# A change to a kernel

A Trainium2 kernel in Tile for eight cores. Each change is traced through the code before it is run; then its result is given, and at the end why.

## The inputs

From the reference program:

~~~python
kernel_name = 'mk_seq_preln_d1_jaxref_r4_8b9ab8'
~~~

The reference program's inputs, by name, type and shape, before any split over the cores:

~~~text
L0_attn_x: bfloat16 [2, 1024, 512]
L0_attn_Wq: bfloat16 [512, 64]
L0_attn_Wk: bfloat16 [512, 64]
L0_attn_Wv: bfloat16 [512, 128]
L0_attn_Wo: bfloat16 [128, 512]
L0_attn_Wb: bfloat16 [512, 64]
L0_attn_bb: bfloat16 [64]
L0_attn_Wd: bfloat16 [512, 64]
L0_attn_bd: bfloat16 [64]
L0_ffn_w1: bfloat16 [1408, 512]
L0_ffn_w2: bfloat16 [1408, 512]
L0_ffn_w3: bfloat16 [512, 1408]
~~~

## The kernel

This version passes the check below.

~~~python
import numpy as np
import ml_dtypes
from concourse import mybir
import concourse.bass as bass
from concourse.libnrt import PhysicalAddress, get_dma_mask_from_physical, logical_to_physical_core_id
A = mybir.AluOpType
F = mybir.ActivationFunctionType
ET = mybir.EngineType
BF = mybir.dt.bfloat16
F32 = mybir.dt.float32
F16 = mybir.dt.float16
I16 = mybir.dt.int16
U16 = mybir.dt.uint16
ALL8 = ("core_a", "core_b", "hbm")
EPS_LN = 1e-5
EPS_Q = 1e-8
NW = 1408 * 512
LEV = [64, 32, 16, 8, 4]
NLEV = len(LEV)
NCOL = 9
def input_shard_spec():
    return {
        "L0_attn_x": ("core_a", ("core_b", "hbm"), None),
        "L0_ffn_w1": (ALL8, None),
        "L0_ffn_w2": (ALL8, None),
        "L0_ffn_w3": (ALL8, None),
    }
def _tables():
    C = 128
    r = np.arange(C)[:, None]
    t = np.arange(C)[None, :]
    M = np.zeros((C, NCOL + 1, C), np.float32)
    M[:, 0] = -1.0 * (r <= t)
    for i, b in enumerate(LEV):
        mid = t // (2 * b) * 2 * b + b
        M[:, 1 + i] = -1.0 * np.where(t < mid, (r > t) & (r < mid), (r >= mid) & (r <= t))
    for j in range(3):
        M[:, 6 + j] = -1.0 * ((r <= t) & (r > 4 * (t // 4) + j))
    M[:, 9] = -1.0 * (r > t)
    mask = np.zeros((C, 3, C), np.float32)
    s = np.arange(C)[:, None]
    mask[:, 0] = (s // 4 == t // 4) & (s <= t)
    for i, b in ((1, 4), (2, 8)):
        mask[:, i] = (s // (2 * b) == t // (2 * b)) & (s % (2 * b) < b) & (t % (2 * b) >= b)
    return M.reshape(C, -1), mask.reshape(C, -1)
def kernel(tc, ins, outs):
    nc = tc.nc
    out = outs[0]
    G8 = [list(range(8))]
    x = ins["L0_attn_x"]
    M_np, mask_np = _tables()
    mt_d = nc.inline_tensor(M_np.astype(np.float16), name="mt")
    mk_d = nc.inline_tensor(mask_np.astype(np.float16), name="mk")
    id_d = nc.inline_tensor(np.eye(128, dtype=np.float32).astype(ml_dtypes.bfloat16), name="ident")
    cm_np = np.zeros((8, 128, 5), np.float32)
    for c in range(8):
        m = [1.0 if j < c % 4 else 0.0 for j in range(3)]
        cm_np[c, :] = [1 - m[1], 1 - m[2], m[0], m[1], m[2]]
    cm_d = nc.inline_tensor(cm_np, name="coremask")
    v, s, pe, gp, sy = nc.vector, nc.scalar, nc.tensor, nc.gpsimd, nc.sync
    with tc.sbuf_pool(name="sb", bufs=1) as sb, tc.psum_pool(name="ps", bufs=1) as ps:
        def T(shape, dt, name):
            return sb.tile(shape, dt, name=name)
        def P(tag, shape=None, dt=F32, name=None):
            return ps.tile(shape or [128, 512], dt, name=name or tag, tag=tag)
        MP = [(0, 2), (2, 6), (6, 8), (8, 11)]
        KP = [(0, 6), (6, 9), (9, 11)]
        gall = T([128, 8, 4], F32, "gall")
        sall = T([128, 8, 130], BF, "sall")
        w12all = [T([128, 8, (b - a) * 128], BF, f"w12all{i}") for i, (a, b) in enumerate(MP)]
        w3all = [T([128, 8, (b - a) * 64], BF, f"w3all{i}") for i, (a, b) in enumerate(KP)]
        land = [T([128, 8, 512], BF, "land0"), T([128, 8, 256], BF, "land1"), T([128, 8, 256], BF, "land2")]
        shared = [gall, sall] + w12all + w3all + land
        with tc.collective(replica_groups=G8, shared_outs=[t[:] for t in shared], sems=15) as cc, \
                tc.manual_schedule(engines={ET.PE, ET.Activation, ET.DVE, ET.SP, ET.Pool}):
            sem = iter(cc.sems)
            def bcast(dst, src):
                h = next(sem)
                inc = cc.remote_dma_broadcast_einops(dst[:], src, remote_sem=h, repeat="R p f -> S p R f")
                cc.wait_inc(h, inc, acquire=[dst[:]])
            s.preload_act_table_set("natural_log_exp_and_others")
            x_sb = T([128, 2, 512], BF, "x_sb")
            W3 = T([128, 3, 4, 64], BF, "W3")
            Wv = T([128, 4, 128], BF, "Wv")
            Wq = T([128, 4, 64], BF, "Wq")
            stage = T([128, 4, 64], BF, "stage_wb")
            v4 = lambda nm: ins[nm][:, :].rearrange("(p a) k -> p a k", a=4)
            w12 = [T([88, 2, 512], BF, f"w{i}s") for i in (1, 2)]
            w3s = T([128, 1408], BF, "w3s")
            Mt = T([128, 1280], F16, "Mt")
            mk = T([128, 384], F16, "mk")
            wo = T([128, 512], BF, "wo")
            cm = T([128, 5], F32, "cm")
            ident = T([128, 128], BF, "ident_sb")
            brow = T([128, 128], BF, "brow")
            bst = T([1, 64], BF, "bst")
            bdc = T([128, 1], BF, "bdc")
            top = T([128, 128], BF, "top")
            sy.dma_start(out=x_sb[:, 0, :], in_=x[0, 0:128, :])
            sy.dma_start(out=stage[:], in_=v4("L0_attn_Wb"))
            sy.dma_start(out=x_sb[:, 1, :], in_=x[0, 128:256, :])
            sy.dma_start(out=W3[:, 1], in_=v4("L0_attn_Wd"))
            sy.dma_start(out=W3[:, 2], in_=v4("L0_attn_Wk"))
            for i, nm in enumerate(("L0_ffn_w1", "L0_ffn_w2")):
                sy.dma_start(out=w12[i][:], in_=ins[nm][:, :].rearrange("(j p) d -> p j d", j=2))
            sy.dma_start(out=Wv[:], in_=v4("L0_attn_Wv"))
            sy.dma_start(out=w3s[0:64], in_=ins["L0_ffn_w3"][:, :])
            sy.dma_start(out=Mt[:], in_=mt_d[:, :])
            sy.dma_start(out=Wq[:], in_=v4("L0_attn_Wq"))
            sy.dma_start(out=wo[:], in_=ins["L0_attn_Wo"][:, :])
            pid_sp = sy.partition_id()
            sy.dma_start(out=cm[:], in_=cm_d[bass.ds(pid_sp, 1), :, :].rearrange("o p f -> (o p) f"))
            gp.dma_start(out=ident[:], in_=id_d[:, :])
            gp.dma_start(out=bst[:], in_=ins["L0_attn_bb"][:].rearrange("(o k) -> o k", o=1))
            gp.memset(brow[:], 0.0)
            gp.dma_start(out=brow[0:1, 64:128], in_=ins["L0_attn_bd"][:].rearrange("(o k) -> o k", o=1))
            gp.memset(top[:], 0.0)
            gp.memset(top[0:1, :], 1.0)
            ones = T([128, 128], BF, "ones")
            gp.memset(ones[:], 1.0)
            onesf = T([128, 128], F32, "onesf")
            gp.memset(onesf[:], 1.0)
            neg = T([128, 128], F16, "neg")
            gp.memset(neg[:], -1.0)
            gp.tensor_scalar(out=brow[0:1, 0:64], in0=bst[:], scalar1=-1.0, scalar2=None, op0=A.mult)
            for c in range(2):
                gp.dma_start(out=bdc[c * 64:(c + 1) * 64, :], in_=ins["L0_attn_bd"][:].rearrange("(k o) -> k o", o=1))
            kz = T([128, 516], BF, "kz")
            gp.memset(kz[:], 0.0)
            tl = T([128, 2], F32, "tl")
            gp.memset(tl[:], 1.0)
            gp.dma_start(out=mk[:], in_=mk_d[:, :])
            gp.dma_start(out=w3s[64:128, 0:1402], in_=ins["L0_ffn_w3"][:, 6:1408])
            bdf = T([128, 1], F32, "bdf")
            gp.tensor_copy(bdf[:], bdc[:])
            wom = T([128, 1], F32, "wom")
            woj = T([128, 512], F32, "woj")
            src, o, n = wo, 0, 256
            while n >= 32:
                gp.tensor_tensor(out=woj[:, o:o + n], in0=src[:, 0:n], in1=src[:, n:2 * n], op=A.add)
                src, o, n = woj[:, o:o + n], o + n, n // 2
            dmy = T([128, 128], BF, "dmy")
            v.memset(dmy[:], 0.0)
            epst = T([128, 1], F32, "epst")
            v.memset(epst[:], EPS_LN)
            gpart = T([128, 4], F32, "gpart")
            v.memset(gpart[:], 0.0)
            s_send = T([128, 130], BF, "s_send")
            v.memset(s_send[:, 128:130], 0.0)
            pid_v = v.partition_id()
            base_v = (pid_v // 4) * 4
            s.activation(W3[:, 0], stage[:], F.Copy, scale=-1.0)
            def fill(dst, n):
                for _ in range(n):
                    pe.matmul(dst[:, 0:128], lhsT=dmy[:], rhs=dmy[:], start=True, stop=True)
            fill(P("b4", name="DM"), 37)
            def stats(src, tag):
                st = T([128, 6], F32, "st" + tag)
                v.bn_stats(st[:], src)
                mv = T([128, 2], F32, "mv" + tag)
                return lambda: (v.bn_aggr(mv[:], st[:]), mv)[1]
            def rstd(mv, tag):
                lv = T([128, 1], F32, "lv" + tag)
                s.activation(lv[:], mv[:, 1:2], F.Ln, bias=epst[:])
                rs = T([128, 1], F32, "rs" + tag)
                s.activation(rs[:], lv[:], F.Exp, scale=-0.5)
                return rs
            xT = T([128, 4, 256], BF, "xT")
            hx = T([128, 2, 512], BF, "hx")
            tpx = [P("b3", [128, 4, 128], BF, "tpx0"), P("b7", [128, 4, 128], BF, "tpx1")]
            TM = [P(f"b{c}", name=f"TM{c}") for c in range(2)]
            KM = P("b4", name="KM")
            V = P("b2", name="V")
            def xpose(c):
                for a in range(4):
                    pe.transpose(tpx[c][:, a, :], hx[:, c, :].rearrange("p (d a) -> p a d", a=4)[:, a, :], ident[:])
            def proj(c):
                cs = slice(c * 128, (c + 1) * 128)
                for a in range(4):
                    pe.matmul(TM[c][:, 0:192], lhsT=xT[:, a, cs], rhs=W3[:, :, a, :], start=(a == 0), stop=False)
                pe.matmul(TM[c][:, 0:128], lhsT=top[:], rhs=brow[:], start=False, stop=True)
            def projv(c):
                cs = slice(c * 128, (c + 1) * 128)
                for a in range(4):
                    pe.matmul(V[:, c * 128:(c + 1) * 128], lhsT=xT[:, a, cs], rhs=Wv[:, a, :], start=(a == 0), stop=(a == 3))
            def projk(c, g, w):
                cs = slice(c * 128, (c + 1) * 128)
                o = (QP if g == 0 else V if g == 1 else KM)[c * 64:(c + 1) * 64, g * 128:(g + 1) * 128]
                for a in range(4):
                    pe.matmul(o, lhsT=w[:, a, :], rhs=xT[:, a, cs], start=(a == 0), stop=(a == 3))
            def apply(dst, src, mv, rs):
                v.tensor_scalar(out=dst, in0=src, scalar1=mv[:, 0:1], scalar2=rs[:], op0=A.subtract, op1=A.mult)
            ab = T([88, 2, 1024], BF, "ab")
            ab3 = T([64, 1408], BF, "ab3")
            def absw(dst, src):
                v.tensor_scalar(out=dst.bitcast(U16), in0=src.bitcast(U16), scalar1=0x7FFF, scalar2=None, op0=A.bitwise_and)
            raw12 = T([128, 1408], BF, "raw12")
            tpw = {}
            def wpose(i, mm=(0, 11)):
                if i < 2:
                    tp = tpw[i] = P(f"b{5 + i}", [128, 4, 176], BF, f"tpw{i}")
                    for k in range(4):
                        for j in range(2):
                            pe.transpose(tp[:, k, j * 88:(j + 1) * 88], w12[i][:, j, k * 128:(k + 1) * 128], ident[0:88, 0:88])
                else:
                    if 2 not in tpw:
                        tpw[2] = P("b6", [128, 11, 64], BF, "tpw3")
                    tp = tpw[2]
                    for m in range(*mm):
                        if m < 5:
                            pe.transpose(tp[:, m::6, :], w3s[:, m:1408:11], ident[:])
                        else:
                            pe.transpose(tp[:, 5, :], w3s[0:64, 5:1408:11], ident[0:64, 0:64])
            def wevac(i, p, f):
                a, b = MP[p]
                o = raw12[:, a * 128:b * 128].rearrange("p (q m w k) -> p w k q m", q=16, w=2, k=4)[:, i]
                f(o, tpw[i][:].rearrange("p k (q m) -> p k q m", m=11)[:, :, :, a:b])
            e = T([128, 2, 128], F32, "e")
            u = T([128, 2, 128], F32, "u")
            l = T([128, 2, 128], F32, "l")
            L = T([128, 2, 64], F16, "L")
            Lf = L[:].rearrange("p c k -> p (c k)")
            dtm = T([128, 2, 64], F32, "dtm")
            dk = T([128, 2, 64], F32, "dk")
            vsb = T([128, 2, 128], BF, "vsb")
            ek = T([128, 128], F32, "ek")
            uk = T([128, 128], F32, "uk")
            lk = T([128, 128], F32, "lk")
            def sp_u(dst, src):
                v.tensor_scalar(out=dst, in0=src, scalar1=1e18, scalar2=1.0, op0=A.min, op1=A.add)
            def sp_L(c):
                v.scalar_tensor_tensor(out=L[:, c], in0=TM[c][:, 0:64], scalar=6.0e4, in1=l[:, c, 0:64], op0=A.min, op1=A.max)
            def sp_d(c):
                v.tensor_tensor(out=dtm[:, c], in0=TM[c][:, 64:128], in1=l[:, c, 64:128], op=A.max)
            f0 = stats(x_sb[:, 0], "a0")
            mv0 = f0()
            f1 = stats(x_sb[:, 1], "a1")
            rs0 = rstd(mv0, "a0")
            mv1 = f1()
            rs1 = rstd(mv1, "a1")
            xc = T([128, 2, 512], BF, "xc")
            def centre(c, mv):
                v.tensor_scalar(out=xc[:, c], in0=x_sb[:, c], scalar1=mv[:, 0:1], scalar2=None, op0=A.subtract)
            apply(hx[:, 0], x_sb[:, 0], mv0, rs0)
            centre(0, mv0)
            xpose(0)
            wpose(0)
            apply(hx[:, 1], x_sb[:, 1], mv1, rs1)
            xpose(1)
            wpose(1)
            absw(ab[:, 0], w12[0][:].rearrange("p j d -> p (j d)"))
            s.copy(xT[:, :, 0:128], tpx[0][:])
            absw(ab[:, 1], w12[1][:].rearrange("p j d -> p (j d)"))
            GP = P("b3", name="GP")
            def magsum(i):
                src, n, k1 = (ab[:, i], 88, 8) if i < 2 else (ab3, 64, 11)
                for k in range(k1):
                    pe.matmul(GP[:, i:i + 1], lhsT=src[:, k * 128:(k + 1) * 128], rhs=ones[0:n, 0:1], start=(k == 0), stop=(k == k1 - 1))
            v.tensor_copy(xT[:, :, 128:256], tpx[1][:])
            proj(0)
            proj(1)
            for p in range(4):
                wevac(0, p, s.copy)
            wevac(1, 0, s.copy)
            absw(ab3[:], w3s[0:64])
            centre(1, mv1)
            s.activation(e[:, 0], TM[0][:, 0:128], F.Exp)
            s.activation(e[:, 1], TM[1][:, 0:128], F.Exp)
            projv(0)
            projv(1)
            sp_u(u[:, 0], e[:, 0])
            s.activation(l[:, 0], u[:, 0], F.Ln)
            sp_u(u[:, 1], e[:, 1])
            s.activation(l[:, 1], u[:, 1], F.Ln)
            for c in range(2):
                projk(c, 2, W3[:, 1])
            sp_L(0)
            sp_L(1)
            s.copy(vsb[:], V[:, 0:256].rearrange("p (c d) -> p c d", c=2))
            s.activation(ek[:], KM[:, 256:384], F.Exp, bias=bdf[:])
            wevac(1, 1, s.copy)
            magsum(0)
            magsum(1)
            sp_d(0)
            sp_d(1)
            for c in range(2):
                v.tensor_tensor(out=dk[:, c], in0=TM[c][:, 128:192], in1=dtm[:, c], op=A.mult)
            YT = {}
            def centred_x(c, h):
                b = (("b2", "b6") if c else ("b4", "b1"))[h]
                YT.setdefault(c, {})[h] = P(b, [128, 2, 128], F32, f"YT{c}{b}")
                for a in (2 * h, 2 * h + 1):
                    pe.matmul(YT[c][a // 2][:, a % 2], lhsT=xc[:, c, a * 128:(a + 1) * 128], rhs=ident[:], start=(a % 2 == 0), stop=False)
            sfx = Mt[:, 1152:1280]
            SU = P("b7", name="SU")
            pe.matmul(SU[:, 64:128], lhsT=sfx, rhs=L[:, 1, :], start=True, stop=True)
            pe.matmul(SU[:, 128:192], lhsT=sfx, rhs=L[:, 0, :], start=True, stop=True)
            pe.matmul(SU[:, 0:64], lhsT=sfx, rhs=L[:, 0, :], start=True, stop=False)
            pe.matmul(SU[:, 0:64], lhsT=neg[:], rhs=L[:, 1, :], start=False, stop=True)
            for h in range(2):
                hs = slice(h * 64, h * 64 + 64)
                pe.matmul(SU[hs, 192:193], lhsT=L[:, 0, :], rhs=neg[:, 0:1], start=True, stop=False)
                pe.matmul(SU[hs, 192:193], lhsT=L[:, 1, :], rhs=neg[:, 0:1], start=False, stop=True)
            pe.matmul(SU[64:128, 193:194], lhsT=L[:, 0, :], rhs=neg[:, 0:1], start=True, stop=True)
            DA = P("b5", name="DA")
            pe.matmul(DA[:], lhsT=Lf, rhs=Mt[:, 512:1024], start=True, stop=True)
            magsum(2)
            es = T([128, 192], F32, "es")
            s.activation(es[:], SU[:, 0:192], F.Exp)
            s.activation(s_send[:, 128:129], SU[:, 192:193], F.Exp)
            s.activation(tl[64:128, 0:1], SU[64:128, 193:194], F.Exp)
            sp_u(uk[:], ek[:])
            wevac(1, 2, v.tensor_copy)
            ks = T([128, 192], BF, "ks")
            v.tensor_tensor(out=ks[:, 0:128], in0=es[:, 0:128], in1=dk[:].rearrange("p c k -> p (c k)"), op=A.mult)
            v.tensor_tensor(out=ks[:, 128:192], in0=es[:, 128:192], in1=dk[:, 0], op=A.mult)
            s.activation(lk[:], uk[:], F.Ln)
            E = T([128, NCOL, 128], BF, "E")
            Ef = E[:].rearrange("p n t -> p (n t)")
            s.activation(Ef[:, 512:1024], DA[:], F.Exp)
            v.tensor_copy(gpart[:, 0:3], GP[:, 0:3])
            bcast(gall, gpart[:])
            dkm = T([128, 128], F32, "dkm")
            dkb = T([128, 128], BF, "dkb")
            v.scalar_tensor_tensor(out=dkm[:], in0=KM[:, 256:384], scalar=bdf[:], in1=lk[:], op0=A.add, op1=A.max)
            for c in range(2):
                projk(c, 1, W3[:, 2])
            ST = P("b1", name="ST")
            for h in range(2):
                hs = slice(h * 64, h * 64 + 64)
                for c in range(2):
                    pe.matmul(ST[hs, 0:128], lhsT=ks[:, c * 64:(c + 1) * 64], rhs=vsb[:, c, :], start=(c == 0), stop=(c == 1))
            pe.matmul(ST[64:128, 128:256], lhsT=ks[:, 128:192], rhs=vsb[:, 0, :], start=True, stop=True)
            QP = P("b3", name="QP")
            for c in range(2):
                projk(c, 0, Wq)
            qb = T([128, 128], BF, "qb")
            S0 = T([128, 128], BF, "S0")
            v.tensor_copy(s_send[:, 0:128], ST[:, 0:128])
            wevac(1, 3, s.copy)
            s.activation(woj[:, 480:512], woj[:, 448:480], F.Copy, scale=-1.0 / 512, accum_out=wom[:])
            s.copy(qb[:], QP[:, 0:128])
            GD = P("b7", name="GD")
            pe.matmul(GD[:, 128:256], lhsT=Lf, rhs=Mt[:, 1024:1152], start=True, stop=True)
            DB = P("b0", name="DB")
            pe.matmul(DB[:], lhsT=Lf, rhs=Mt[:, 0:512], start=True, stop=True)
            s.activation(Ef[:, 1024:1152], GD[:, 128:256], F.Exp)
            s.copy(S0[64:128], ST[64:128, 128:256])
            s.activation(Ef[:, 0:512], DB[:], F.Exp)
            v.tensor_tensor(out=dkb[:], in0=V[:, 128:256], in1=dkm[:], op=A.mult)
            v.tensor_copy(kz[:].rearrange("p (j s) -> p j s", s=129)[:, :, 0:128:4], dkb[:].rearrange("p (t j) -> p j t", j=4))
            centred_x(0, 0)
            centred_x(1, 0)
            GA = P("b3", name="GA")[:, 0:32]
            woc = T([128, 512], BF, "woc")
            s.activation(woc[:], wo[:], F.Identity, bias=wom[:])
            pe.matmul(GA, lhsT=onesf[:], rhs=gall[:].rearrange("p r f -> p (r f)"), start=True, stop=True)
            centred_x(0, 1)
            bcast(sall, s_send[:])
            gam = T([128, 4], F32, "gam")
            inv = T([128, 4], F32, "inv")
            raw3 = T([128, 704], BF, "raw3")
            SC, OT = {}, {}
            for c in range(2):
                SC[c] = P("b3" if c else "b5", name=f"SC{c}")
            SD = [P("b0" if c else "b7", name=f"SD{c}") for c in range(2)]
            Q = T([128, NCOL, 128], BF, "Q")
            K = T([128, NLEV, 128], BF, "K")
            def qmul(a, b):
                v.tensor_tensor(out=Q[:, a:b], in0=E[:, a:b], in1=qb[:].unsqueeze(1).to_broadcast([128, b - a, 128]), op=A.mult)
            def kmul(a, b):
                v.tensor_tensor(out=K[:, a:b], in0=E[:, 1 + a:1 + b], in1=dkb[:].unsqueeze(1).to_broadcast([128, b - a, 128]), op=A.mult)
            cp = T([128, 3], F32, "cp")
            gp.tensor_scalar(out=cp[:], in0=cm[:, 2:5], scalar1=tl[:, 0:1], scalar2=None, op0=A.mult)
            gp.tensor_tensor(out=Q[:, 8], in0=E[:, 8], in1=qb[:], op=A.mult)
            gp.tensor_tensor(out=Q[:, 0], in0=E[:, 0], in1=qb[:], op=A.mult)
            qmul(4, 8)
            kmul(3, 5)
            v.tensor_reduce(out=gam[:], in_=GA.rearrange("p (r f) -> p f r", r=8), axis=mybir.AxisListType.X, op=A.add)
            qmul(1, 4)
            v.tensor_scalar(out=inv[:], in0=gam[:], scalar1=1.0 / NW, scalar2=EPS_Q, op0=A.mult, op1=A.add)
            kmul(0, 3)
            tt = T([128, 2], F32, "tt")
            cw = T([128, 2], F32, "cw")
            Qw = T([128, 3, 128], BF, "Qw")
            v.tensor_tensor(out=tt[:], in0=sall[:, bass.ds(base_v + 1, 2), 128], in1=cm[:, 0:2], op=A.max)
            v.reciprocal(inv[:], inv[:])
            v.tensor_scalar(out=cw[:], in0=cp[:, 0:2], scalar1=tt[:, 1:2], scalar2=None, op0=A.mult)
            q12 = T([128, 176, 2, 4], I16, "q12")
            q3 = T([128, 704], I16, "q3")
            s12 = T([128, 1408], BF, "s12")
            s3 = T([128, 704], BF, "s3")
            r12 = raw12[:].rearrange("p (i w k) -> p i w k", w=2, k=4)
            q12f = q12[:].rearrange("p i w k -> p (i w k)")
            am = T([128, 2, 512], BF, "am")
            def score_a():
                for j in range(4):
                    for c in range(2):
                        rows = slice(c * 64, (c + 1) * 64)
                        rhs = qb[rows, :] if j == 3 else Q[rows, 6 + j, :]
                        pe.matmul(SC[c][:, 0:128], lhsT=kz[rows, j * 128:(j + 1) * 128], rhs=rhs, start=(j == 0), stop=(j == 3))
                for i, li in ((1, 4), (2, 3)):
                    for c in range(2):
                        rows = slice(c * 64, (c + 1) * 64)
                        pe.matmul(SC[c][:, i * 128:(i + 1) * 128], lhsT=K[rows, li, :], rhs=Q[rows, 1 + li, :], start=True, stop=True)
            def score_b():
                for li in range(3):
                    b = LEV[li]
                    for p0 in range(0, 128, 2 * b):
                        for c in range(2):
                            rows = slice(c * 64, (c + 1) * 64)
                            pe.matmul(SD[c][p0:p0 + b, p0 + b:p0 + 2 * b], lhsT=K[rows, li, p0:p0 + b], rhs=Q[rows, 1 + li, p0 + b:p0 + 2 * b], start=True, stop=True)
            def attend(c):
                for i in range(4):
                    pe.matmul(OT[c][:, 0:128], lhsT=vsb[:, c, :], rhs=am[:, c, i * 128:(i + 1) * 128], start=(c == 0 and i == 0), stop=(c == 1 and i == 3))
            def incoming():
                pe.matmul(OT[1][:, 0:128], lhsT=S0[64:128], rhs=Q[64:128, 0, :], start=True, stop=False)
                for j in (2, 1, 0):
                    for c in range(2):
                        rows = slice(c * 64, (c + 1) * 64)
                        pe.matmul(OT[c][:, 0:128], lhsT=Sl[rows, j, :], rhs=Qw[rows, j], start=False, stop=(c == 0 and j == 0))
            oT = T([128, 256], BF, "oT")
            yT = T([128, 2, 4, 128], BF, "yT")
            sq = T([128, 2, 4, 128], BF, "sq")
            rb = T([128, 2, 128], F32, "rb")
            rl = T([128, 2, 128], F32, "rl")
            x2T = T([128, 2, 4, 128], BF, "x2T")
            SS = {}
            def centred_o(c):
                for a in range(4):
                    pe.matmul(YT[c][a // 2][:, a % 2], lhsT=woc[:, a * 128:(a + 1) * 128], rhs=oT[:, c * 128:(c + 1) * 128], start=False, stop=(a % 2 == 1))
            def sq_out(c, h):
                s.activation(sq[:, c, 2 * h:2 * h + 2], YT[c][h][:], F.Square)
                v.tensor_copy(yT[:, c, 2 - 2 * h:4 - 2 * h], YT[c][1 - h][:])
            def sumsq(c, aa=(0, 4)):
                if c not in SS:
                    SS[c] = P("b3", [128, 128], F32, f"SS{c}")
                for a in range(*aa):
                    pe.matmul(SS[c][:], lhsT=ones[:], rhs=sq[:, c, a], start=(a == 0), stop=(a == 3))
            def rstd_y(c):
                s.activation(rl[:, c], SS[c][:], F.Ln, scale=1.0 / 512, bias=epst[:])
                s.activation(rb[:, c], rl[:, c], F.Exp, scale=-0.5)
            def scale_y(c):
                v.tensor_tensor(out=x2T[:, c], in0=yT[:, c], in1=rb[:, c].unsqueeze(1).to_broadcast([128, 4, 128]), op=A.mult)
            def quant_v(p):
                a, b = MP[p][0] * 16, MP[p][1] * 16
                for w in range(2):
                    v.tensor_scalar(out=q12[:, a:b, w, :], in0=r12[:, a:b, w, :], scalar1=inv[:, w:w + 1], scalar2=1.0, op0=A.mult, op1=A.min)
                quant_b(p)
            def quant_a(p):
                a, b = MP[p][0] * 16, MP[p][1] * 16
                gp.tensor_scalar(out=q12[:, a:b, 0, :], in0=r12[:, a:b, 0, :], scalar1=inv[:, 0:1], scalar2=None, op0=A.mult)
                s.activation(q12[:, a:b, 1, :], r12[:, a:b, 1, :], F.Copy, scale=inv[:, 1:2])
            def quant_b(p):
                a, b = MP[p][0] * 128, MP[p][1] * 128
                v.tensor_scalar(out=s12[:, a:b], in0=q12f[:, a:b], scalar1=1.0, scalar2=-1.0, op0=A.min, op1=A.max)
                bcast(w12all[p], s12[:, a:b])
            s.activation(Qw[:, 2], Q[:, 0], F.Copy, scale=cp[:, 2:3])
            quant_a(0)
            gp.tensor_scalar(out=Qw[:, 0], in0=Q[:, 0], scalar1=cw[:, 0:1], scalar2=tt[:, 0:1], op0=A.mult, op1=A.mult)
            s.activation(Qw[:, 1], Q[:, 0], F.Copy, scale=cw[:, 1:2])
            score_a()
            wpose(2, (0, 2))
            for c in range(2):
                fill(SD[c], 1)
            score_b()
            wpose(2, (2, 6))
            Sl = T([128, 3, 128], BF, "Sl")
            v.tensor_tensor(out=am[:, 0, 0:384], in0=SC[0][:, 0:384], in1=mk[:], op=A.mult)
            for c in range(2):
                s.copy(am[:, c, 384:512], SD[c][:, 0:128])
            quant_b(0)
            s.copy(raw3[:], tpw[2][:].rearrange("p m h -> p (m h)"))
            v.tensor_copy(Sl[:], sall[:, bass.ds(base_v, 3), 0:128])
            v.tensor_tensor(out=am[:, 1, 0:384], in0=SC[1][:, 0:384], in1=mk[:], op=A.mult)
            OT[0] = P("b5", name="OT0")
            OT[1] = P("b0", name="OT1")
            attend(0)
            incoming()
            s.copy(oT[:, 0:128], OT[0][:, 0:128])
            quant_v(1)
            attend(1)
            centred_o(0)
            centred_x(1, 1)
            s.copy(oT[:, 128:256], OT[1][:, 0:128])
            sq_out(0, 0)
            sq_out(0, 1)
            centred_o(1)
            sumsq(0, (0, 2))
            sq_out(1, 0)
            sq_out(1, 1)
            hid = T([128, 2, 11, 128], BF, "hid")
            GR = [(0, 2), (2, 4), (4, 6), (6, 8), (8, 10), (10, 11)]
            XB = [4, 1, 5, 6, 2]
            xn = [0]
            def up(c, g, raw=False, mid=None):
                m0, m1 = GR[g]
                n = m1 - m0
                X = P(f"b{XB[xn[0] % 5]}", [128, 2, 2, 128], F32, f"X{c}_{g}")
                xn[0] += 1
                for w in range(2):
                    for m in range(m0, m1):
                        pi = [i for i, (a, b) in enumerate(MP) if a <= m < b][0]
                        st8 = (MP[pi][1] - MP[pi][0]) * 8
                        wv = w12all[pi][:].rearrange("p r f -> p (r f)").rearrange("p (c s) -> p s c", s=st8)
                        if mid and (w, m) == (0, m0 + 1):
                            mid()
                        for k in range(4):
                            pe.matmul(X[:, w, m - m0, :], lhsT=wv[:, (m - MP[pi][0]) * 8 + w * 4 + k, :], rhs=(yT if raw else x2T)[:, c, k, :], start=(k == 0), stop=(k == 3))
                return X
            def gate(c, g, X, raw=False):
                m0, m1 = GR[g]
                n = m1 - m0
                sg = sb.tile([128, 2, 128], F32, name="sg", tag="sg", bufs=3)
                s.activation(sg[:, 0:n], X[:, 0, 0:n], F.Sigmoid)
                (gp if raw else v).tensor_tensor(out=hid[:, c, m0:m1, :], in0=X[:, 1, 0:n], in1=sg[:, 0:n], op=A.mult)
            def scaled(c, X):
                Xs = sb.tile([128, 2, 2, 128], F32, name="Xs", tag="Xs", bufs=4)
                v.tensor_tensor(out=Xs[:], in0=X[:], in1=rb[:, c].unsqueeze(1).unsqueeze(1).to_broadcast([128, 2, 2, 128]), op=A.mult)
                return Xs
            def zinit(c, d0, d1, b):
                Z[c, d0] = P(b, name=f"Z{c}{d0}")
                pe.matmul(Z[c, d0][:, d0 * 64:d1 * 64], lhsT=oT[:, c * 128:(c + 1) * 128], rhs=wo[:, d0 * 64:d1 * 64], start=True, stop=False)
            def down(c, d0, d1, m0=0, m1=11):
                for m in range(m0, m1):
                    pi = [i for i, (a, b) in enumerate(KP) if a <= m < b][0]
                    wv = w3all[pi][:].rearrange("p r (m d) -> p m r d", d=64)
                    pe.matmul(Z[c, d0][:, d0 * 64:d1 * 64], lhsT=hid[:, c, m, :], rhs=wv[:, m - KP[pi][0], d0:d1], start=False, stop=(m == 10))
            def settle(c, d0, d1):
                v.tensor_tensor(out=zsb[:, c, d0:d1], in0=Z[c, d0 // 64][:, d0:d1], in1=x_sb[:, c, d0:d1], op=A.add)
            zsb = T([128, 2, 512], BF, "zsb")
            Z = {}
            X = up(0, 0, True, lambda: sumsq(0, (2, 4)))
            quant_v(2)
            rstd_y(0)
            scale_y(0)
            quant_v(3)
            zinit(1, 0, 2, "b0")
            zinit(1, 2, 4, "b7")
            sumsq(1)
            rstd_y(1)
            s.preload_act_table_set("sigmoid_and_others")
            Xs = [scaled(0, X)]
            X = up(1, 0, True)
            scale_y(1)
            Xs.append(scaled(1, X))
            v.tensor_scalar(out=q3[:], in0=raw3[:], scalar1=inv[:, 2:3], scalar2=1.0, op0=A.mult, op1=A.min)
            v.tensor_scalar(out=s3[:], in0=q3[:], scalar1=-1.0, scalar2=None, op0=A.max)
            for i in range(len(KP)):
                bcast(w3all[i], s3[:, KP[i][0] * 64:KP[i][1] * 64])
            gate(0, 0, Xs[0], True)
            gate(1, 0, Xs[1], True)
            zinit(0, 0, 8, "b3")
            for c, g in ((0, 1), (0, 2), (1, 1), (0, 3), (0, 4), (0, 5)):
                gate(c, g, up(c, g))
            down(0, 0, 8)
            settle(0, 0, 512)
            for g in range(2, 6):
                gate(1, g, up(1, g))
            pieces = [(0, 0, 512, 1), (1, 0, 256, 2), (1, 256, 512, 2)]
            down(1, 0, 2, 0, 8)
            down(1, 2, 4, 0, 4)
            down(1, 0, 2, 8, 11)
            settle(1, 0, 128)
            down(1, 2, 4, 4, 11)
            settle(1, 128, 256)
            for i, b in ((2, "b5"), (3, "b3")):
                zinit(1, 2 * i, 2 * i + 2, b)
                down(1, 2 * i, 2 * i + 2)
                settle(1, 128 * i, 128 * i + 128)
            psem = list(sem)[:6]
            ov = out[:, :, :].rearrange("b t d -> (b t) d").rearrange("(r c p) d -> c p r d", c=2, p=128)
            for arm in tc.SwitchCoreId([ET.Pool, ET.SP], n=128):
                r = arm.logical % 8
                phys = [logical_to_physical_core_id(arm.logical - r + q, arm.node_id_4, trn_type="TRN2") for q in range(8)]
                masks = [get_dma_mask_from_physical(p, phys[0]) for p in phys]
                pa = PhysicalAddress.from_phys(phys[0], node_id=arm.node_id_4)
                for i, (c, d0, d1, n) in enumerate(pieces):
                    w = (d1 - d0) // n
                    for p in range(0, d1 - d0 if r else 0, w):
                        cc.remote_dma(land[i][:, r, p:p + w], zsb[:, c, d0 + p:d0 + p + w], remote_sem=psem[2 * i + (r >= 4)], pid=pa.pnc, routing_id=pa.rid, dma_engine_mask=masks[r])
                    if not r:
                        sy.dma_start(out=ov[c][:, 0, d0:d1], in_=zsb[:, c, d0:d1])
                        for h, (a, b) in enumerate(((1, 4), (4, 8))):
                            cc.wait_inc(psem[2 * i + h], n * sum(bin(masks[q]).count("1") for q in range(a, b)), acquire=[land[i][:, a:b]])
                            sy.dma_start(out=ov[c][:, a:b, d0:d1], in_=land[i][:, a:b])
~~~

## The check

Each version is built for the chip and then run in the instruction-level simulator with its race detector on. The run must end, and the outputs must be finite and agree with the reference within bounds. A version can fail by a data race, a semaphore race, a deadlock, NaN or inf, wrong values, a read of memory that it has not written, or a refusal by the build. The simulator fills memory that was never written with NaN and refuses most reads of bytes that still belong to an earlier tile. Tile gives a tile its slot at its first write; tiles of one tag take their slots in the order in which the code first writes them, while other ready work may be reordered; a deadlock over slots is found when the kernel is built.

## Change 1, to the kernel above

~~~diff
--- before.py
+++ after.py
@@ -379,12 +379,12 @@
             v.tensor_reduce(out=gam[:], in_=GA.rearrange("p (r f) -> p f r", r=8), axis=mybir.AxisListType.X, op=A.add)
             qmul(1, 4)
             v.tensor_scalar(out=inv[:], in0=gam[:], scalar1=1.0 / NW, scalar2=EPS_Q, op0=A.mult, op1=A.add)
+            tt = T([128, 2], F32, "tt")
+            v.tensor_tensor(out=tt[:], in0=sall[:, bass.ds(base_v + 1, 2), 128], in1=cm[:, 0:2], op=A.max)
+            v.reciprocal(inv[:], inv[:])
             kmul(0, 3)
-            tt = T([128, 2], F32, "tt")
             cw = T([128, 2], F32, "cw")
             Qw = T([128, 3, 128], BF, "Qw")
-            v.tensor_tensor(out=tt[:], in0=sall[:, bass.ds(base_v + 1, 2), 128], in1=cm[:, 0:2], op=A.max)
-            v.reciprocal(inv[:], inv[:])
             v.tensor_scalar(out=cw[:], in0=cp[:, 0:2], scalar1=tt[:, 1:2], scalar2=None, op0=A.mult)
             q12 = T([128, 176, 2, 4], I16, "q12")
             q3 = T([128, 704], I16, "q3")
@@ -455,8 +455,8 @@
                 a, b = MP[p][0] * 128, MP[p][1] * 128
                 v.tensor_scalar(out=s12[:, a:b], in0=q12f[:, a:b], scalar1=1.0, scalar2=-1.0, op0=A.min, op1=A.max)
                 bcast(w12all[p], s12[:, a:b])
+            quant_a(0)
             s.activation(Qw[:, 2], Q[:, 0], F.Copy, scale=cp[:, 2:3])
-            quant_a(0)
             gp.tensor_scalar(out=Qw[:, 0], in0=Q[:, 0], scalar1=cw[:, 0:1], scalar2=tt[:, 0:1], op0=A.mult, op1=A.mult)
             s.activation(Qw[:, 1], Q[:, 0], F.Copy, scale=cw[:, 1:2])
             score_a()
@@ -486,14 +486,21 @@
             sq_out(0, 0)
             sq_out(0, 1)
             centred_o(1)
+            Z = {}
+            def zinit(c, d0, d1, b):
+                Z[c, d0] = P(b, name=f"Z{c}{d0}")
+                pe.matmul(Z[c, d0][:, d0 * 64:d1 * 64], lhsT=oT[:, c * 128:(c + 1) * 128], rhs=wo[:, d0 * 64:d1 * 64], start=True, stop=False)
+            zinit(1, 0, 2, "b0")
+            zinit(1, 2, 4, "b7")
             sumsq(0, (0, 2))
+            zinit(0, 0, 8, "b3")
             sq_out(1, 0)
             sq_out(1, 1)
             hid = T([128, 2, 11, 128], BF, "hid")
             GR = [(0, 2), (2, 4), (4, 6), (6, 8), (8, 10), (10, 11)]
-            XB = [4, 1, 5, 6, 2]
+            XB = [5, 1, 4, 6, 2]
             xn = [0]
-            def up(c, g, raw=False, mid=None):
+            def up(c, g, raw=False, mid=None, kord=(0, 1, 2, 3)):
                 m0, m1 = GR[g]
                 n = m1 - m0
                 X = P(f"b{XB[xn[0] % 5]}", [128, 2, 2, 128], F32, f"X{c}_{g}")
@@ -505,8 +512,8 @@
                         wv = w12all[pi][:].rearrange("p r f -> p (r f)").rearrange("p (c s) -> p s c", s=st8)
                         if mid and (w, m) == (0, m0 + 1):
                             mid()
-                        for k in range(4):
-                            pe.matmul(X[:, w, m - m0, :], lhsT=wv[:, (m - MP[pi][0]) * 8 + w * 4 + k, :], rhs=(yT if raw else x2T)[:, c, k, :], start=(k == 0), stop=(k == 3))
+                        for i, k in enumerate(kord):
+                            pe.matmul(X[:, w, m - m0, :], lhsT=wv[:, (m - MP[pi][0]) * 8 + w * 4 + k, :], rhs=(yT if raw else x2T)[:, c, k, :], start=(i == 0), stop=(i == 3))
                 return X
             def gate(c, g, X, raw=False):
                 m0, m1 = GR[g]
@@ -518,9 +525,6 @@
                 Xs = sb.tile([128, 2, 2, 128], F32, name="Xs", tag="Xs", bufs=4)
                 v.tensor_tensor(out=Xs[:], in0=X[:], in1=rb[:, c].unsqueeze(1).unsqueeze(1).to_broadcast([128, 2, 2, 128]), op=A.mult)
                 return Xs
-            def zinit(c, d0, d1, b):
-                Z[c, d0] = P(b, name=f"Z{c}{d0}")
-                pe.matmul(Z[c, d0][:, d0 * 64:d1 * 64], lhsT=oT[:, c * 128:(c + 1) * 128], rhs=wo[:, d0 * 64:d1 * 64], start=True, stop=False)
             def down(c, d0, d1, m0=0, m1=11):
                 for m in range(m0, m1):
                     pi = [i for i, (a, b) in enumerate(KP) if a <= m < b][0]
@@ -529,14 +533,11 @@
             def settle(c, d0, d1):
                 v.tensor_tensor(out=zsb[:, c, d0:d1], in0=Z[c, d0 // 64][:, d0:d1], in1=x_sb[:, c, d0:d1], op=A.add)
             zsb = T([128, 2, 512], BF, "zsb")
-            Z = {}
-            X = up(0, 0, True, lambda: sumsq(0, (2, 4)))
+            X = up(0, 0, True, lambda: sumsq(0, (2, 4)), (2, 3, 0, 1))
             quant_v(2)
             rstd_y(0)
             scale_y(0)
             quant_v(3)
-            zinit(1, 0, 2, "b0")
-            zinit(1, 2, 4, "b7")
             sumsq(1)
             rstd_y(1)
             s.preload_act_table_set("sigmoid_and_others")
@@ -550,7 +551,6 @@
                 bcast(w3all[i], s3[:, KP[i][0] * 64:KP[i][1] * 64])
             gate(0, 0, Xs[0], True)
             gate(1, 0, Xs[1], True)
-            zinit(0, 0, 8, "b3")
             for c, g in ((0, 1), (0, 2), (1, 1), (0, 3), (0, 4), (0, 5)):
                 gate(c, g, up(c, g))
             down(0, 0, 8)
@@ -564,7 +564,7 @@
             settle(1, 0, 128)
             down(1, 2, 4, 4, 11)
             settle(1, 128, 256)
-            for i, b in ((2, "b5"), (3, "b3")):
+            for i, b in ((2, "b4"), (3, "b3")):
                 zinit(1, 2 * i, 2 * i + 2, b)
                 down(1, 2 * i, 2 * i + 2)
                 settle(1, 128 * i, 128 * i + 128)
~~~

### Trace

1. Hunks in order.
 - a: `tt` and `v.reciprocal(inv[:], inv[:])` move ahead of `kmul(0, 3)` on VectorE. Buffers: `tt`, `inv`, `sall`, `cm`.
 - b: `quant_a(0)` moves ahead of the `Qw[:, 2]` activation. Buffers: `q12`, `raw12`, `inv`, `Qw`.
 - c: `Z` and `zinit` move up. Z(1,0) on b0 and Z(1,2) on b7 now come before `sumsq(0, (0, 2))`, and Z(0,0) on b3 comes right after it.
 - d: `XB` becomes `[5, 1, 4, 6, 2]`, and `up` gains `kord`.
 - e: the old `zinit` definition, `Z = {}` and the three old calls go; the first `up` takes `(2, 3, 0, 1)`.
 - f: the last loop takes b4 in place of b5.

2. Hunk a. Does each moved read have its writer before it? `inv` is written by the `v.tensor_scalar` just above. `sall` is filled by `bcast(sall, s_send[:])`, whose `cc.wait_inc` acquires it earlier. `cm` is loaded by SP near the top. `kmul` reads `E` and `dkb`, neither of which is touched by the moved lines. `cw` still follows both `tt` and `cp`. Nothing is read early.

3. Hunk b. `quant_a(0)` reads `r12[:, 0:32]` and `inv`. The `wevac(0, p, ...)` and `wevac(1, 0, ...)` calls wrote `raw12`, and the reciprocal precedes. `Qw[:, 2]` needs `cp` and `Q[:, 0]`, both still earlier. The swap changes only the ScalarE and GpSimd order.

4. Hunk d, the sum order. `start=(i == 0), stop=(i == 3)` counts positions, so with kord (2,3,0,1) the first matmul, k=2, starts the group and k=1 stops it. The weight index still uses `k`, and so does `yT[:, c, k, :]`. `sq_out(0, 0)` writes `yT[:, 0, 2:4]` and `sq_out(0, 1)` writes `yT[:, 0, 0:2]`, both ahead. The sum covers all four k.

5. Hunk d, banks. The twelve `up` tiles go (0,0) b5, (1,0) b1, (0,1) b4, (0,2) b6, (1,1) b2, (0,3) b5, (0,4) b1, (0,5) b4, (1,2) b6, (1,3) b2, (1,4) b5, (1,5) b1. X0_0 on b5 follows OT0, which is read by `s.copy(oT[:, 0:128], ...)` before. The final Z on b4 follows X0_5, read by its gate. These tags alone close.

6. Hunk c, b0 and b7. b0 held OT1, whose last reader `s.copy(oT[:, 128:256], OT[1][:, 0:128])` precedes, and that copy also writes zinit's `lhsT`. b7 held SD0, read by the `am[:, c, 384:512]` copy. Both slots can be released before the matmuls.

7. Hunk c, b3. The pool has `bufs=1`, so each tag has one slot. First writes of b3 from here on: `sumsq(0, (0, 2))` writes SS0, then `zinit(0, 0, 8, "b3")` writes Z00, then `sumsq(1)` writes SS1, then Z(1,6). Previously Z00 came after SS1.
 Question: can SS0 be released before Z00's first write? Its accessors also include `lambda: sumsq(0, (2, 4))`, called inside `up(0, 0, ...)`, and `rstd_y(0)`, whose `s.activation(rl[:, c], SS[c][:], F.Ln, ...)` reads it. Both stand later in the code. Under `tc.manual_schedule(engines={ET.PE, ...})` the zinit matmul is ahead of the remaining sumsq matmuls on PE, so it waits for a release that needs instructions behind it on its own queue.

8. Question: would reordering of ready PE work rescue it? Suppose SS0 finishes and Z00 takes b3. Then SS1 must wait for Z00's release. Z00 is last written by `down(0, 0, 8)` at m=10 and read by `settle(0, 0, 512)`. `down` reads `hid[:, 0, 8:10]`, produced by `gate(0, 4, ...)`, so X0_4 must be written in b1. b1 holds X1_0, whose reader is `scaled(1, X)`, needing `rb[:, 1]` from `rstd_y(1)`, which reads SS1. So SS1 waits for Z00, Z00 for X0_4, X0_4 for X1_0, and X1_0 for SS1. This loop closes through data and slots, independent of queue order.

9. Remaining places. `settle` finds `Z[c, d0 // 64]`: (0,0), (1,0), (1,2), (1,4) and (1,6) all have entries, since `128 // 64` is 2. `Z` is a plain dictionary that is defined before any use. No new operand type appears: zinit still reads bf16 SBUF and writes fp32 PSUM, and Z00 is 512 fp32, one full 2 KiB bank as the Trainium skill's PSUM page allows.

10. Weighing. Hunks a, b, d and f close. Hunk c puts Z00 between SS0's two halves and ahead of SS1 in the single b3 slot, which gives a cycle on PE order and a second one through X1_0 that holds on any order. No data race or wrong value can be met earlier, because a slot deadlock is found when the kernel is built. The forecast is a deadlock over tag b3.

Verdict before the run: it deadlocks (chance of passing: 2 in 100).

### Result

The version deadlocked.

~~~text
concourse.bass_interp.DeadlockException: Deadlock detected!
Tile Z00_590 (needed by I-591, InstMatmult from kernel.py::492) is waiting for a slot of tag 'b3' of pool 'ps' (bufs=1); all of that tag's slots are held by SS0_587.
If the tiles on a line above must be live at the same time, raise bufs= for their tag or give some of them another tag.
Core 0, ins I-599, InstMatmult from kernel.py::516 deadlocked waiting for instruction I-591, InstMatmult from kernel.py::492 to start in instruction I-599
Core 0, ins I-600, InstMatmult from kernel.py::516 deadlocked waiting for instruction I-599, InstMatmult from kernel.py::516 to start in instruction I-600
Core 0, ins I-601, InstMatmult from kernel.py::516 deadlocked waiting for instruction I-600, InstMatmult from kernel.py::516 to start in instruction I-601
Core 0, ins I-603, InstMatmult from kernel.py::439 deadlocked waiting for instruction I-602, InstMatmult from kernel.py::516 to start in instruction I-603
Core 0, ins I-604, InstMatmult from kernel.py::439 deadlocked waiting for instruction I-603, InstMatmult from kernel.py::439 to start in instruction I-604
Core 0, ins I-605, InstMatmult from kernel.py::516 deadlocked waiting for instruction I-604, InstMatmult from kernel.py::439 to start in instruction I-605
Core 0, ins I-606, InstMatmult from kernel.py::516 deadlocked waiting for instruction I-605, InstMatmult from kernels/tile_own_6
~~~

## Trying a fix

Step 7 found it: Z00_590, needed by I-591, waits for the b3 slot held by SS0_587, with I-603 and I-604 queued behind. The message is cut. Only `zinit(0, 0, 8, "b3")` is at fault; it must follow both SS tiles, since no other bank is free.

~~~diff
--- before.py
+++ after.py
@@ -494,5 +494,4 @@
             zinit(1, 2, 4, "b7")
             sumsq(0, (0, 2))
-            zinit(0, 0, 8, "b3")
             sq_out(1, 0)
             sq_out(1, 1)
@@ -552,4 +551,5 @@
             gate(0, 0, Xs[0], True)
             gate(1, 0, Xs[1], True)
+            zinit(0, 0, 8, "b3")
             for c, g in ((0, 1), (0, 2), (1, 1), (0, 3), (0, 4), (0, 5)):
                 gate(c, g, up(c, g))
~~~

Tag b3 is again first written by SS0, SS1, Z00 and the last Z, each after the readers of the one before. The early Z tiles on b0 and b7 follow OT1 and SD0, whose readers are done. The new XB order gives b5 after OT0 and leaves b4 free after X0_5. A second fault hidden by the build deadlock remains possible in the moved `tt` or `quant_a(0)`, but their operands are all written earlier. Chance of passing: 93 in 100.

The patched version passed the check.

The run confirms that the deadlock is gone; the patched version was not run on a chip. The patch cures the fault and gives up only the early Z00. "no other bank is free" is false: b5 is free once OT0 is copied, until the first `up` takes it, so Z00 on b5, with b5 out of `XB` and `xn[0] % 5` made `% 4`, is another place (not run). "must follow both SS tiles" holds within b3. The kept hunks are not proven singly.

## Why change 1 failed

The deciding rule, from the message and the code: a tag with one slot gives the next tile its slot only after the last accessor of the tile before it. The release itself is not printed; the code gives it. In the kernel before the change, the b3 `zinit` came after `sumsq(1)` and `rstd_y(1)`, so all accessors of both sums stood ahead of it.

On a chip. The build stops while the instructions are being ordered, so no program exists and nothing reaches a chip.

The trace in hindsight. Step 7 decided it, and the message bears it out. Step 8's second loop, through SS1, Z00, X0_4 and X1_0, holds in the code, but the message does not show it (not run). The patched version lacks it, since Z00 follows SS1 there.

Step 3 is false in "The swap changes only the ScalarE and GpSimd order": the Pool order is the same, `q12` before `Qw[:, 0]` in both versions, so only ScalarE's order changes.

The patched version keeps the swaps, the new `XB`, `kord` and the two early Z tiles on b0 and b7, so the doubts of steps 2 to 6 are settled for the simulator, with those parts taken together.

To carry over. When a PSUM tile's first write is moved earlier within a one-slot tag, list every later access of the tile that holds the slot, including calls hidden in a lambda, and see whether any of them stands behind the moved write on the same engine, or waits, through data or slots, for anything that does or that needs the moved tile.
